# Overflow pass of the expert stage: branch threshold on all five engines, and pacing of the dropped-row scatters

A Trainium2 kernel in raw Bass, reviewed for correctness before it was run.

## The reference

~~~python
import numpy as np
import jax
import jax.numpy as jnp
def _softmax(x, axis=-1):
    return jax.nn.softmax(x, axis=axis)
def _gelu(x):
    return jax.nn.gelu(x, approximate=True)
def _silu(x):
    return jax.nn.silu(x)
def _sigmoid(x):
    return jax.nn.sigmoid(x)
def _layernorm(x, axis=-1, eps=1e-05):
    m = jnp.mean(x, axis=axis, keepdims=True)
    v = jnp.var(x, axis=axis, keepdims=True)
    return (x - m) / jnp.sqrt(v + eps)
def _scatter_add(tgt, idx, src, axis=0):
    return tgt.at[idx].add(src)
def _segment_sum(src, seg, n):
    return jax.ops.segment_sum(src, seg, n)
kernel_name = 'mk_gps_d1_gnn_r8_c30f04'
def setup_inputs(seed: int=0):
    np.random.seed(seed)
    _w = jnp.asarray
    def _rec_inputs():
        import jax
        import jax.numpy as jnp
        _gk = jax.random.key(seed)
        x = -0.0002117 + 1 * jax.random.normal(jax.random.fold_in(_gk, 1), (1250, 512), jnp.float32)
        src = jax.random.randint(jax.random.fold_in(_gk, 2), (20000,), 0, 1250, jnp.int32)
        dst = jnp.minimum((1250 * jax.random.uniform(jax.random.fold_in(_gk, 3), (20000,)) ** 2.0).astype(jnp.int32), 9999)
        _o = jnp.argsort(dst, stable=True)
        src = src[_o]
        dst = dst[_o]
        return (x, src, dst)
    x, src, dst = _rec_inputs()
    def _L0_gnn_setup():
        import jax, jax.numpy as jnp
        import numpy as np
        BN_EPS = 1e-05
        def batch_norm(h, gamma, beta):
            mu = jnp.mean(h, axis=0)
            var = jnp.var(h, axis=0)
            return (h - mu) * jax.lax.rsqrt(var + BN_EPS) * gamma + beta
        key = jax.random.key(seed)
        ks = jax.random.split(key, 6)
        N, E, dim = (6250, 200000, 512)
        hidden = dim * 2
        x = jax.random.normal(ks[0], (N, dim), dtype=jnp.float32)
        edge_index = jax.random.randint(ks[1], (2, E), 0, N, dtype=jnp.int64)
        s1 = 1.0 / np.sqrt(dim)
        s2 = 1.0 / np.sqrt(hidden)
        return {'x': x, 'edge_index': edge_index, 'eps': jnp.float32(0.0), 'W1': jax.random.uniform(ks[2], (dim, hidden), jnp.float32, -s1, s1), 'b1': jnp.zeros((hidden,), jnp.float32), 'g1': jnp.ones((hidden,), jnp.float32), 'be1': jnp.zeros((hidden,), jnp.float32), 'W2': jax.random.uniform(ks[3], (hidden, dim), jnp.float32, -s2, s2), 'b2': jnp.zeros((dim,), jnp.float32), 'g2': jnp.ones((dim,), jnp.float32), 'be2': jnp.zeros((dim,), jnp.float32)}
    _L0_gnn_all = _L0_gnn_setup()
    _L0_gnn_in = {k: v for k, v in _L0_gnn_all.items() if k in ('eps', 'W1', 'b1', 'g1', 'be1', 'W2', 'b2', 'g2', 'be2')}
    del _L0_gnn_all
    def _L0_mix_setup():
        import jax, jax.numpy as jnp
        import numpy as np
        B, S, DM = (4, 1024, 512)
        H = 8
        D = DM // H
        def _feature_map(t):
            return jax.nn.elu(t) + 1.0
        key = jax.random.key(seed)
        ks = jax.random.split(key, 9)
        s = 1.0 / np.sqrt(DM)
        x = jax.random.normal(ks[0], (B, S, DM), dtype=jnp.float32)
        Wq = jax.random.normal(ks[1], (DM, DM), dtype=jnp.float32) * s
        bq = jnp.zeros((DM,), dtype=jnp.float32)
        Wk = jax.random.normal(ks[2], (DM, DM), dtype=jnp.float32) * s
        bk = jnp.zeros((DM,), dtype=jnp.float32)
        Wv = jax.random.normal(ks[3], (DM, DM), dtype=jnp.float32) * s
        bv = jnp.zeros((DM,), dtype=jnp.float32)
        Wp = jax.random.normal(ks[4], (DM, DM), dtype=jnp.float32) * s
        bp = jnp.zeros((DM,), dtype=jnp.float32)
        return {'x': x, 'Wq': Wq, 'bq': bq, 'Wk': Wk, 'bk': bk, 'Wv': Wv, 'bv': bv, 'Wp': Wp, 'bp': bp}
    _L0_mix_all = _L0_mix_setup()
    _L0_mix_in = {k: v for k, v in _L0_mix_all.items() if k in ('Wq', 'bq', 'Wk', 'bk', 'Wv', 'bv', 'Wp', 'bp')}
    del _L0_mix_all
    def _L0_ffn_setup():
        import jax, jax.numpy as jnp
        import numpy as np
        K_ACTIVE = 2
        CAP_FACTOR = 4
        def _route(x, hash_proj, k):
            logits = jnp.einsum('td,hde->hte', x, hash_proj)
            cand = jnp.argmax(logits, axis=-1)
            scores = jnp.take_along_axis(logits, cand[..., None], axis=-1)[..., 0]
            cand_t = cand.T
            scores_t = scores.T
            top_s, top_i = jax.lax.top_k(scores_t, k)
            sel = jnp.take_along_axis(cand_t, top_i, axis=1)
            return sel
        def _moe(x, sel, W1, W2):
            T, d = x.shape
            E = W1.shape[0]
            k = sel.shape[1]
            C = CAP_FACTOR * T * k // E
            se = sel.reshape(-1)
            oh = jax.nn.one_hot(se, E, dtype=jnp.int32)
            pos = jnp.take_along_axis(jnp.cumsum(oh, axis=0) - 1, se[:, None], axis=1)[:, 0]
            keep = pos < C
            posc = jnp.where(keep, pos, 0)
            xr = jnp.repeat(x, k, axis=0)
            xr = jnp.where(keep[:, None], xr, 0.0)
            buf = jnp.zeros((E, C, d), x.dtype).at[se, posc].add(xr)
            h = jax.nn.gelu(jnp.einsum('ecd,edf->ecf', buf, W1), approximate=False)
            y = jnp.einsum('ecf,efd->ecd', h, W2)
            out = y[se, posc] * keep[:, None].astype(x.dtype)
            return out.reshape(T, k, d)
        key = jax.random.key(seed)
        k1, k2, k3, k4 = jax.random.split(key, 4)
        B, S, D, F, E, H = (4, 256, 512, 256, 64, 4)
        hidden_states = jax.random.normal(k1, (B, S, D), dtype=jnp.float32)
        hash_proj = jax.random.normal(k2, (H, D, E), dtype=jnp.float32)
        W1 = jax.random.normal(k3, (E, D, F), dtype=jnp.float32) * (1.0 / np.sqrt(D))
        W2 = jax.random.normal(k4, (E, F, D), dtype=jnp.float32) * (1.0 / np.sqrt(F))
        return {'hidden_states': hidden_states, 'hash_proj': hash_proj, 'W1': W1, 'W2': W2}
    _L0_ffn_all = _L0_ffn_setup()
    _L0_ffn_in = {k: v for k, v in _L0_ffn_all.items() if k in ('hash_proj', 'W1', 'W2')}
    del _L0_ffn_all
    return {'x': x, 'src': src, 'dst': dst, 'L0_gnn_eps': _L0_gnn_in['eps'], 'L0_gnn_W1': _L0_gnn_in['W1'], 'L0_gnn_b1': _L0_gnn_in['b1'], 'L0_gnn_g1': _L0_gnn_in['g1'], 'L0_gnn_be1': _L0_gnn_in['be1'], 'L0_gnn_W2': _L0_gnn_in['W2'], 'L0_gnn_b2': _L0_gnn_in['b2'], 'L0_gnn_g2': _L0_gnn_in['g2'], 'L0_gnn_be2': _L0_gnn_in['be2'], 'L0_mix_Wq': _L0_mix_in['Wq'], 'L0_mix_bq': _L0_mix_in['bq'], 'L0_mix_Wk': _L0_mix_in['Wk'], 'L0_mix_bk': _L0_mix_in['bk'], 'L0_mix_Wv': _L0_mix_in['Wv'], 'L0_mix_bv': _L0_mix_in['bv'], 'L0_mix_Wp': _L0_mix_in['Wp'], 'L0_mix_bp': _L0_mix_in['bp'], 'L0_ffn_hash_proj': _L0_ffn_in['hash_proj'], 'L0_ffn_W1': _L0_ffn_in['W1'], 'L0_ffn_W2': _L0_ffn_in['W2']}
def reference(x, src, dst, L0_gnn_eps, L0_gnn_W1, L0_gnn_b1, L0_gnn_g1, L0_gnn_be1, L0_gnn_W2, L0_gnn_b2, L0_gnn_g2, L0_gnn_be2, L0_mix_Wq, L0_mix_bq, L0_mix_Wk, L0_mix_bk, L0_mix_Wv, L0_mix_bv, L0_mix_Wp, L0_mix_bp, L0_ffn_hash_proj, L0_ffn_W1, L0_ffn_W2):
    import jax
    import jax.numpy as jnp
    def _L0_gnn_ref(x, edge_index, eps, W1, b1, g1, be1, W2, b2, g2, be2):
        import jax, jax.numpy as jnp
        import numpy as np
        BN_EPS = 1e-05
        def batch_norm(h, gamma, beta):
            mu = jnp.mean(h, axis=0)
            var = jnp.var(h, axis=0)
            return (h - mu) * jax.lax.rsqrt(var + BN_EPS) * gamma + beta
        N = x.shape[0]
        src, dst = (edge_index[0], edge_index[1])
        agg = jax.ops.segment_sum(x[src], dst, num_segments=N)
        h = (1.0 + eps) * x + agg
        h = jax.nn.relu(batch_norm(h @ W1 + b1, g1, be1))
        h = h @ W2 + b2
        h = jax.nn.relu(batch_norm(h, g2, be2))
        return x + h
    def _L0_mix_ref(x, Wq, bq, Wk, bk, Wv, bv, Wp, bp):
        import jax, jax.numpy as jnp
        import numpy as np
        B, S, DM = (4, 1024, 512)
        H = 8
        D = DM // H
        def _feature_map(t):
            return jax.nn.elu(t) + 1.0
        b, s, _ = x.shape
        q = _feature_map(x @ Wq + bq).reshape(b, s, H, D)
        k = _feature_map(x @ Wk + bk).reshape(b, s, H, D)
        v = (x @ Wv + bv).reshape(b, s, H, D)
        kv = jnp.einsum('bshd,bshe->bhde', k, v)
        z = 1.0 / jnp.einsum('bshd,bhd->bsh', q, k.sum(axis=1))
        out = jnp.einsum('bshd,bhde,bsh->bshe', q, kv, z)
        out = out.reshape(b, s, H * D)
        return out @ Wp + bp
    def _L0_ffn_ref(hidden_states, hash_proj, W1, W2):
        import jax, jax.numpy as jnp
        import numpy as np
        K_ACTIVE = 2
        CAP_FACTOR = 4
        def _route(x, hash_proj, k):
            logits = jnp.einsum('td,hde->hte', x, hash_proj)
            cand = jnp.argmax(logits, axis=-1)
            scores = jnp.take_along_axis(logits, cand[..., None], axis=-1)[..., 0]
            cand_t = cand.T
            scores_t = scores.T
            top_s, top_i = jax.lax.top_k(scores_t, k)
            sel = jnp.take_along_axis(cand_t, top_i, axis=1)
            return sel
        def _moe(x, sel, W1, W2):
            T, d = x.shape
            E = W1.shape[0]
            k = sel.shape[1]
            C = CAP_FACTOR * T * k // E
            se = sel.reshape(-1)
            oh = jax.nn.one_hot(se, E, dtype=jnp.int32)
            pos = jnp.take_along_axis(jnp.cumsum(oh, axis=0) - 1, se[:, None], axis=1)[:, 0]
            keep = pos < C
            posc = jnp.where(keep, pos, 0)
            xr = jnp.repeat(x, k, axis=0)
            xr = jnp.where(keep[:, None], xr, 0.0)
            buf = jnp.zeros((E, C, d), x.dtype).at[se, posc].add(xr)
            h = jax.nn.gelu(jnp.einsum('ecd,edf->ecf', buf, W1), approximate=False)
            y = jnp.einsum('ecf,efd->ecd', h, W2)
            out = y[se, posc] * keep[:, None].astype(x.dtype)
            return out.reshape(T, k, d)
        B, S, D = hidden_states.shape
        x = hidden_states.reshape(B * S, D)
        sel = _route(x, hash_proj, K_ACTIVE)
        expert_outputs = _moe(x, sel, W1, W2)
        out = expert_outputs.mean(axis=1)
        return out.reshape(B, S, D)
    edge_index = jnp.stack([src, dst])
    xn = _layernorm(x, axis=-1)
    x = x + _L0_gnn_ref(xn, edge_index, L0_gnn_eps, L0_gnn_W1, L0_gnn_b1, L0_gnn_g1, L0_gnn_be1, L0_gnn_W2, L0_gnn_b2, L0_gnn_g2, L0_gnn_be2) + _L0_mix_ref(xn[None], L0_mix_Wq, L0_mix_bq, L0_mix_Wk, L0_mix_bk, L0_mix_Wv, L0_mix_bv, L0_mix_Wp, L0_mix_bp)[0]
    x = x + _L0_ffn_ref(_layernorm(x, axis=-1)[None], L0_ffn_hash_proj, L0_ffn_W1, L0_ffn_W2)[0]
    return x
_drawn_inputs = setup_inputs
def setup_inputs(seed=0):
    import zlib
    import numpy as np
    out = dict(_drawn_inputs(seed))
    spreads = {'L0_gnn_b1': (0.0, 2.0),
     'L0_gnn_g1': (1.0, 0.2),
     'L0_gnn_be1': (0.0, 0.1),
     'L0_gnn_b2': (0.0, 2.0),
     'L0_gnn_g2': (1.0, 0.2),
     'L0_gnn_be2': (0.0, 0.1),
     'L0_mix_bq': (0.0, 2.0),
     'L0_mix_bk': (0.0, 2.0),
     'L0_mix_bv': (0.0, 0.1),
     'L0_mix_bp': (0.0, 0.1)}
    factors = {'L0_mix_Wq': 12.218, 'L0_mix_Wk': 3.862}
    for name, (base, spread) in spreads.items():
        noise = np.random.default_rng([zlib.crc32(name.encode()), seed]).standard_normal(out[name].shape)
        drawn = base * np.exp(spread * noise) if base else spread * noise
        out[name] = jnp.asarray(drawn.astype(out[name].dtype))
    for name, factor in factors.items():
        out[name] = (out[name] * factor).astype(out[name].dtype)
    return out
~~~

## The kernel before

This version passed the check below.

Parts that the change does not touch are left out, as marked.

~~~python
import concourse.bass as bass
from concourse import mybir
from contextlib import ExitStack
import math
F32 = mybir.dt.float32
I32 = mybir.dt.int32
U32 = mybir.dt.uint32
BF16 = mybir.dt.bfloat16
F16 = mybir.dt.float16
F32R = mybir.dt.float32r
ALU = mybir.AluOpType
ACT = mybir.ActivationFunctionType
AX = mybir.AxisListType
N = 1250
NT = 10
D = 512
HID = 1024
NE = 20000
ET = 157
WIN = 28
WMAX, KSLOT = 44, 960
OHG = 4
SPREAD = 15
BATCH = [(0, 1), (1, 3), (3, 6), (6, 10)]
ROOTS = 2
NEWTON = 14
NX, NY = 5, 4
CH = [(0, 418), (418, 416), (834, 416)]
NEXP = 64
CAP = 156
FILL = 13
# ... lines 32 to 50 left out
GRP = edge_groups()
NG = len(GRP)
# ... lines 53 to 134 left out
LATE = 3
GROUPS = [(0, 4), (4, 8), (8, NT)]
XAT_AFTER = [[], [0], [1, 2], [3]]
ARGMAX = [(0, 3), (3, 5), (5, 7), (7, 9), (9, NT)]
# ... lines 139 to 147 left out
def bank_plan(order):
# ... lines 149 to 194 left out
    for key in keys:
        fill(key, nb % 8)
        nb += 1
    for key in ("below0", "below1", "slots", "most"):
        fill(key, nb % 8)
        nb += 1
# ... lines 201 to 218 left out
def gnn_mix_moe(nc, x_in, edg_in, chk_in, wcol_in, low_in, w1g, w2g, wqkvp, hp_in, vec_in, brow_in, cst_in, we_in, out):
    xn_d = nc.dram_tensor("xn_rows", [N, D], F32, kind="Internal").ap()
    xx_d = nc.dram_tensor("xx_rows", [N, D], F32, kind="Internal").ap()
    y_d = nc.dram_tensor("y_rows", [2 * N, D], F32, kind="Internal").ap()
    with ExitStack() as ctx:
        def sb(name, shape, dt=F32):
            return ctx.enter_context(nc.sbuf_tensor(name, shape, dt))
        def sem(name):
            return ctx.enter_context(nc.semaphore("s_" + name))
        mm, transpose = nc.tensor.matmul, nc.tensor.transpose
        V, A, G = nc.vector, nc.scalar, nc.gpsimd
        SPLIT, END = 20240, 44204
        cuts = [0, 5000, 10000, SPLIT, 27896, 32896, 36992, END]
        with ExitStack() as names:
            ROUND = [names.enter_context(nc.sbuf_tensor(f"ROUND_{q}", [128, cuts[q + 1] - cuts[q]], F32R))
# ... lines 234 to 243 left out
        XA = sb("XA", [128, NT, D])
        CST = sb("CST", [128, 743])
        VEC = sb("VEC", [128, 45])
        XG4 = sb("XG4", [128, D])
        KSUM = sb("KSUM", [128, D])
        KVB = sb("KVB", [128, 4, 128])
        KSB = sb("KSB", [128, 4, 128])
        EXTRA = sb("EXTRA", [128, 4096])
        KS32 = by(EXTRA[:, 2048:2176], 4)
        EDG = by(EXTRA[:, 2176:2176 + 2 * ET].bitcast(I32), 2)
        LOROW = sb("LOROW", [1, NG], I32)
        FLAG = sb("FLAG", [1, 4])
        FLAGI = sb("FLAGI", [1, 4], I32)
        EST = sb("EST", [128, 4])
        DC = sb("DC", [128, 2])
        IC = sb("IC", [128, 2], I32)
        ST = sb("ST", [128, NT, 6])
        MV = sb("MV", [128, NT, 2])
        RR = sb("RR", [128, NT])
        NM = sb("NM", [128, NT])
        RP1 = sb("RP1", [128, NT])
        BST = sb("BST", [128, 2, 3, 6])
        BMV = sb("BMV", [128, 2, 8])
        NEG1 = sb("NEG1", [128, 1])
        BQ1 = sb("BQ1", [128, 4])
        OPE = sb("OPE", [128, 1])
        EPS = sb("EPS", [128, 1])
        TRIB = sb("TRIB", [128, 128], BF16)
        ONEB = sb("ONEB", [128, 128], BF16)
        TIDX = sb("TIDX", [128, 32], I32)
        SCIDX = sb("SCIDX", [128, 32], I32)
        PS = ctx.enter_context(nc.psum_tensor("PS", [128, 8, 512], F32))
        IDN = CST[:, 0:128]
        TRI = CST[:, 128:256]
        IOTA = CST[:, 256:544]
        BD = CST[:, 544:672]
        VAL = CST[:, 672:682]
        AID = CST[:, 682:702]
        ONE = CST[:, 742:743]
# ... lines 283 to 286 left out
        XT, HTL, HTH = by(big(XT0, 5000), 4), by(rounded(XT0, 5000), 4), by(rounded(XT0 + 5000, 5000), 4)
        HTHf = HTH.bitcast(F32)
        XN, XNL, XNH = by(big(XN0, 5120), NT), by(rounded(XN0, 5120), NT), by(rounded(XN0 + 5120, 5120), NT)
        XNHf, XNLf = XNH.bitcast(F32), XNL.bitcast(F32)
        AT16 = by(big(AT0, 6250).bitcast(F16), NT)
        ATR = [rounded(AT0 + 6400 + 418 * s, 418) for s in range(3)]
        QT = by(big(QT0, 5000), 4)
        QZL, QZH = by(rounded(QT0, 5000), 4), by(rounded(RW0, 5000), 4)
        QZHf = QZH.bitcast(F32)
        GTS = by(big(KK0, 2048), 4)
        TMP = by(big(TM0, 2048), 4)
        WV = by(big(TM0, 2048), 4)
        WK, WQ = by(big(RW0, 2048), 4), by(big(RW0 + 2048, 2048), 4)
        PHI = [TMP[:, 0, :], TMP[:, 2, :], big(KK0, 512), big(KK0 + 512, 512)]
        BK, BP = big(BR0, 512), KSB[:, :, :].rearrange("p r e -> p (r e)")
        KEYOH = by(big(XT0 + 5000, OHG * KSLOT // 2).bitcast(F16), OHG)
        SRCOH = big(XT0 + 7240, OHG * 256).bitcast(F16).rearrange("p (g m w) -> p g m w", g=OHG, m=4)
        KEYF, SMF, NSM = (big(XT0 + 8264 + ET * q, ET) for q in range(3))
        IOTA16 = big(XT0 + 5000 + OHG * KSLOT // 2, NT * WMAX // 2).bitcast(F16)
        DIF = by(big(XT0 + 8884, 512).bitcast(F16), 8)
        WP = by(big(OH0, 2048), 4)
        CHK, WCOL = by(big(QT0 + 4100, 2 * ET).bitcast(I32), 2), big(QT0 + 4100 + 3 * ET, ET)
        NWV = by(big(QT0 + 4900, 16), 4)
        SELB = big(XT0 + 9868, 128)
        KBI, REL, ORD = (big(XT0 + 9396 + ET * q, ET) for q in range(3))
        FRWi = big(QT0 + 4100 + 2 * ET, ET)[0:1, :].bitcast(I32)
        ZR = [XG4[:, 0:418], KVB[:, :, :].rearrange("p r e -> p (r e)")[:, 0:418], XG4[:, 0:418]]
        ML, MH = by(rounded(AT0, 2048), 4), by(rounded(AT0 + 2048, 2048), 4)
# ... lines 315 to 325 left out
        HPX = by(big(XT0 + 5000, 1028), 4)
        HP = HPX[:, :, 0:256]
        ZERO = KVB[:, :, :].rearrange("p r e -> p (r e)")
        XNF = XN
        GXW = big(TM0, 512)
        OHW = big(TM0 + 512, 256)
        IOTAW = IOTA[:, 0:250]
        TM2 = by(big(41088, 2048), 4)
        RB = big(43136, 1024)
        RT = big(XT0, 4608)
        LG = big(41232, 2560).rearrange("p (a e) -> p a e", a=4 * NT)
        WIN1, WIN2 = (big(43792 + 160 * q, 160).rearrange("p (i a b) -> p i a b", i=NT, a=4) for q in range(2))
        IOTB, REV = big(44112, 32).bitcast(BF16), big(44144, 32).bitcast(BF16)
        AHL = big(44176, 20).bitcast(BF16)
        AHI, ALO = AHL[:, 0:20], AHL[:, 20:40]
# ... lines 341 to 345 left out
        IOTAQ = scr(64).bitcast(F16)
        BEFORE = scr(16).rearrange("p (a b) -> p a b", a=4)
        SAME = scr(20)
        MX, IR, RANK = scr(40), scr(40), scr(40)
        PICK = scr(80).rearrange("p (i k h) -> p i k h", i=NT, k=2)
        REST = scr(20)
        SEL = scr(10).bitcast(BF16)
        SELI, ODDI = scr(20).bitcast(I32), scr(20).bitcast(I32)
        ODD, SIGN, BASE, PAIR = scr(20), scr(20), scr(20), scr(20)
        RAW, POSf, QS = scr(20), scr(20), scr(20)
        NM2, RSTD, VHX, SQX = scr(NT), scr(32), scr(32), scr(32)
        BSX = scr(12).rearrange("p (j a) -> p j a", j=2)
        MVX = scr(4).rearrange("p (j a) -> p j a", j=2)
        SHX, NWT = scr(2).bitcast(I32), scr(2)
        FIRST = scr(1)
        QP = scr(10).bitcast(F16)
        OHS = scr(320).bitcast(BF16).rearrange("p (i e) -> p i e", i=NT)
        EQB = scr(768).bitcast(BF16).rearrange("p (a e) -> p a e", e=NEXP)
        OHE = RT[:, 0:640].bitcast(BF16).rearrange("p (i k e) -> p i k e", i=NT, k=2)
        PRD = RT[:, 640:1920].rearrange("p (i k e) -> p i k e", i=NT, k=2)
        LQ = RT[:, 1920:3200].bitcast(BF16).rearrange("p (a q) -> p a q", a=20)
        RP, RPH, RPL = (RT[:, 3200 + 320 * q:3520 + 320 * q].bitcast(BF16).rearrange("p (a r) -> p a r", a=20)
                        for q in range(3))
        VIDX = RT[:, 4200:4264].rearrange("p (a r) -> p a r", a=2)
        XG = [TM2[:, 0, :], TM2[:, 1, :], TM2[:, 2, :], XG4[:, :], big(4608, D)]
        HG = S1[:, 900:1412].rearrange("p (s d) -> p s d", s=2)
        SQUARE = S1[:, 1412:1924]
        HT = TM2[:, 3, :].rearrange("p (s d) -> p s d", s=2)
        XTT = [a[:, :, :].rearrange("p r e -> p (r e)") for a in (KSB, KVB)]
        YS = [RB[:, 0:512], RB[:, 512:1024], KSUM[:, :], big(4096, D)]
        YL = big(20240, 10240).rearrange("p (i a d) -> p i a d", i=NT, a=2)
        HOT = by(rounded(KK0, 1250 * LATE), LATE)
        YHI, YLO = (by(rounded(36992 + 512 * LATE * q, 512 * LATE), LATE) for q in range(2))
        LTK, LTQ = big(32800, LATE), by(big(32800 + LATE, 5 * LATE), LATE)
# ... lines 380 to 385 left out
        PARTED = [(big(5120, 768), 0), (big(32528, 256), 768), (XA[:, 8:10, :].rearrange("p i d -> p (i d)"), 1024)]
        NR = len(ring) + 1
        NPR = (NR + 1) // 2
        SPLIT_W = range(NR, NR + 6)
# ... lines 390 to 415 left out
        (s_pool, s_key, s_dif, s_oh, s_soa, s_sod, s_koh, s_st, s_sq, s_rr, s_xn, s_xh, s_xl, s_res0, s_ke,
         s_phi, s_ksum, s_g, s_ope, s_qe, s_q, s_atr, s_agg, s_hth, s_htl, s_qz, s_qzl,
         s_kvt, s_mh) = (
            sem(n) for n in ("pool", "key", "dif", "oh", "soa", "sod", "koh", "st", "sq", "rr", "xn", "xh", "xl", "res0",
                             "ke", "phi", "ksum", "g", "ope", "qe", "q", "atr",
                             "agg", "hth", "htl", "qz", "qzl", "kvt", "mh"))
        s_hot, s_xz, s_nwt = sem("hot"), sem("xz"), sem("nwt")
        (s_link, s_w1h, s_w1s, s_w2s, s_nv, s_ns, s_nb, s_relu, s_h1h, s_h1s, s_xst, s_rstd, s_nm, s_sel, s_par, s_lgz, s_ohs, s_lq,
         s_tidx, s_res, s_most) = (
            sem(n) for n in ("link", "w1h", "w1s", "w2s", "nv", "ns", "nb", "relu", "h1h", "h1s", "xst", "rstd", "nm", "sel",
                             "par", "lgz", "ohs", "lq", "tidx", "res", "most"))
        fu = {n: sem("fu_" + n) for n in
              ("load", "idx", "w", "row", "xt", "xc", "up", "gelu", "down", "yc", "sc", "xg", "ys", "hid", "dve", "tab", "end", "nrm", "fin", "drop", "dy")}
        ra = {n: sem("ra_" + n) for n in ("one", "sum", "end", "x", "t", "u", "s")}
        ra.update({n: fu[n] for n in ("idx", "row", "dve")})
        M2 = CAP - 64
        EX = big(20240, 2048)
# ... lines 433 to 438 left out
        XRAW = big(26660, D)[0:M2, :]
        DROP, DIDX = big(27172, 20), big(27192, 20).bitcast(I32)
        IT, IS = big(26640, 1)[0:M2, :].bitcast(I32), big(26641, 1)[0:M2, :].bitcast(I32)
        DSTC, SRCC = EDG[:, 1, :], EDG[:, 0, :]
        NKEY = {"key": 1, "bad": 2, "flag": 3}
        TILES = [0] + [t + m for t, m, _ in GRP]
        SRC_ON_ACT = [g % 3 != 0 for g in range(NG)]
        def stored(sems, last, n):
            return [(sems[q % n], 16 * (q // n + 1)) for q in range(max(0, last - n + 1), last + 1)]
        LAST = [(31 - LATE - q) // NY + 1 for q in range(NY)]
# ... lines 449 to 458 left out
        def tensor(pe):
# ... lines 460 to 468 left out
            for step in order:
# ... lines 470 to 591 left out
                elif kind == "wide":
                    pe.wait_ge(s_key, NKEY["flag"])
                    far = pe.value_load(FLAGI[0:1, 0:1], min_val=0, max_val=2000)
                    with pe.If(far >= WIN):
                        wide_pe(pe)
                elif kind == "m":
# ... lines 598 to 709 left out
            ins.then_inc(full[b], 1)
            b, use = at_of("most")
            pe.wait_ge(moved[b], use - 1)
            pe.wait_ge(s_most, 1)
# ... lines 714 to 729 left out
                    if r == 31:
                        pe.wait_ge(sd_half, 32)
                    else:
                        pe.wait_ge(sd_we[r % NPR], landed(r))
                    for k in range(4):
                        for j in range(2):
                            ins = mm(PS[64 * j:64 * j + 64, b, 0:256], XTT[s][:, 128 * k + 64 * j:128 * k + 64 * j + 64],
                                     weights(2 * r + j, 256 * k, 256), start=(k == 0), stop=(k == 3))
                elif kind == "hid":
                    bu, uu = at_of(("up", r))
                    pe.wait_ge(moved[bu], uu)
                    for f2 in range(2):
                        ins = transpose(PS[:, b, 128 * f2:128 * f2 + 128], HG[:, s, 128 * f2:128 * f2 + 128], IDN)
                else:
                    bh, uh = at_of(("hid", r))
                    pe.wait_ge(moved[bh], uh)
                    if r == 31:
                        pe.wait_ge(sd_we[r % NPR], landed(r))
                    for f2 in range(2):
                        for j in range(2):
                            ins = mm(PS[64 * j:64 * j + 64, b, :], HT[:, s, 128 * f2 + 64 * j:128 * f2 + 64 * j + 64],
                                     weights(2 * r + j, 1024 + 512 * f2, 512), start=(f2 == 0), stop=(f2 == 1))
                ins.then_inc(full[b], 1)
            pe.wait_ge(s_res, 1)
            most = pe.value_load(FLAGI[0:1, 1:2], min_val=0, max_val=2 * N)
            with pe.If(most >= 64):
                end_of_experts(pe)
                full_pe(pe)
            for i in range(NT + 1):
                for j, ts in ((i, range(LATE - 1)), (i - 1, range(LATE - 1, LATE))):
                    if 0 <= j < NT:
                        n, (b, use) = rows(j), at_of(("fin", j))
                        for t in ts:
                            if t == 0 and j < 8:
                                pe.wait_ge(moved[b], use - 1)
                            elif t == 0:
                                pe.wait_ge(s_res, 1 + j - 8 + 1)
                            if j == 0:
                                pe.wait_ge(s_hot, t + 1)
                                bd, ud = at_of(("down", 32 - LATE + t))
                                pe.wait_ge(moved[bd], ud)
                            mm(PS[0:n, b, :], HOT[:, t, 128 * j:128 * j + n], YHI[:, t, :], start=(t == 0), stop=False)
                            ins = mm(PS[0:n, b, :], HOT[:, t, 128 * j:128 * j + n], YLO[:, t, :], start=False,
                                     stop=(t == LATE - 1))
                        if j < i:
                            ins.then_inc(full[b], 1)
        def vector(dve):
            done = [0]
            def link(ins):
                done[0] += 1
                ins.then_inc(s_link, 1)
# ... lines 781 to 786 left out
            for step in order:
# ... lines 788 to 950 left out
                elif kind == "widev":
                    dve.wait_ge(s_key, NKEY["flag"])
                    dve.wait_ge(s_htl, 12)
                    far = dve.value_load(FLAGI[0:1, 0:1], min_val=0, max_val=2000)
                    with dve.If(far >= WIN):
                        wide_dve(dve)
                elif kind == "ml":
# ... lines 958 to 1106 left out
            V.tensor_scalar(TIDX[:, :], SCIDX[:, :], 1, None, ALU.arith_shift_right).then_inc(s_tidx, 1)
            b, use = at_of("most")
            dve.wait_ge(full[b], use)
            V.tensor_reduce(FLAG[0:1, 1:2], PS[0:1, b, 0:128], AX.X, ALU.max).then_inc(moved[b], 1)
# ... lines 1111 to 1134 left out
                    if r % 2 == 1 and r // 2 + 1 < 16:
                        root(r // 2 + 1)
                elif kind == "down":
                    dve.wait_ge(full[b], use)
                    t = r - (32 - LATE)
                    if r >= NY:
                        dve.wait_ge(sd_ys[r % NY], 16 * min(r // NY, LAST[r % NY]))
                    if t >= 0:
                        link(V.tensor_tensor(YS[r % NY], PS[:, b, :], XG[r % NX], ALU.add))
                        link(V.tensor_scalar(YHI[:, t, :], YS[r % NY], 0.5, None, ALU.mult))
                        V.scalar_tensor_tensor(YLO[:, t, :], YS[r % NY], 0.5, YHI.bitcast(F32)[:, t, :], ALU.mult,
                                               ALU.subtract).then_inc(moved[b], 1)
                    else:
                        V.tensor_tensor(YS[r % NY], PS[:, b, :], XG[r % NX], ALU.add).then_inc(moved[b], 1)
                    if r == 31 - 2 * LATE:
                        link(V.tensor_copy(LTK, TIDX[:, 32 - LATE:32]))
                        link(V.scalar_tensor_tensor(LTQ, IOTA[:, 0:5].unsqueeze(1).broadcast_to([128, LATE, 5]), -250.0,
                                                    LTK.unsqueeze(2).broadcast_to([128, LATE, 5]), ALU.mult, ALU.add))
                    if 32 - 2 * LATE <= r < 32 - LATE:
                        t = r - (32 - 2 * LATE)
                        V.tensor_tensor(HOT[:, t, :].rearrange("p (q w) -> p q w", q=5),
                                        IOTA[:, 0:250].unsqueeze(1).broadcast_to([128, 5, 250]),
                                        LTQ[:, t, :].unsqueeze(2).broadcast_to([128, 5, 250]), ALU.is_equal).then_inc(s_hot, 1)
            dve.wait_ge(s_res, 1)
            most = dve.value_load(FLAGI[0:1, 1:2], min_val=0, max_val=2 * N)
            with dve.If(most >= 64):
                end_of_experts(dve)
                full_dve(dve)
            dve.wait_ge(s_nm, NT)
            link(V.tensor_scalar(NM2, NM[:, :], -2.0, None, ALU.mult))
            for i in range(NT + 1):
                if i < NT:
                    n = rows(i)
                    dve.wait_ge(sd_row[i], 32)
                    done[0] += 1
                    V.scalar_tensor_tensor(YL[0:n, i, 0, :], YL[0:n, i, 0, :], NM2[0:n, i:i + 1], YL[0:n, i, 1, :], ALU.add,
                                           ALU.add).then_inc(s_link, 1)
                if i > 0:
                    n, (b, use) = rows(i - 1), at_of(("fin", i - 1))
                    y = YL[0:n, i - 1, 0, :]
                    dve.wait_ge(full[b], use)
                    dve.wait_ge(s_link, done[0] - (1 if i < NT else 0))
                    V.scalar_tensor_tensor(y, y, 0.5, PS[0:n, b, :], ALU.mult, ALU.add).then_inc(s_res, 1)
        def scalar(act):
            act.dma_start(CST[:, :], cst_in[:, 0:743]).then_inc(sd_cst, 16)
            act.dma_start(WK, wqkvp[0].rearrange("(k p) n -> p k n", p=128)).then_inc(sd_w["k"], 16)
            act.dma_start(VEC[:, :], vec_in[:, :]).then_inc(sd_vec, 16)
            act.dma_start(BK, brow_in[:, 0:512]).then_inc(sd_brow, 16)
            act.dma_start(BP, brow_in[:, 512:1024]).then_inc(sd_brow, 16)
            act.dma_start(SELB, cst_in[:, 743:871]).then_inc(sd_brow, 16)
            act.dma_start(WQ, wqkvp[2].rearrange("(k p) n -> p k n", p=128)).then_inc(sd_w["q"], 16)
# ... lines 1186 to 1327 left out
                    act.wait_ge(s_xst, r)
                A.activation(SQUARE, XG[r % NX], ACT.Square, accum_out=SQX[:, r:r + 1]).then_inc(s_xst, 1)
            for step in [ro[0], ro[2], ro[1], *ro[3:]]:
                kind, r, (b, use) = step[0], step[1], at_of(step)
                s = r % 2
                if kind == "tr":
                    act.wait_ge(full[b], use)
                    if r >= 2:
                        bu, uu = at_of(("up", r - 2))
                        act.wait_ge(full[bu], uu)
                    A.copy(XTT[s][:, :], PS[:, b, :]).then_inc(moved[b], 1)
                    if r == 0:
                        squares(0)
                        squares(1)
                elif kind == "up":
                    act.wait_ge(full[b], use)
                    if r >= 2:
                        bh, uh = at_of(("hid", r - 2))
                        act.wait_ge(full[bh], uh)
                    act.wait_ge(s_rstd, r // 2 + 1)
                    A.activation(HG[:, s, :], PS[:, b, 0:256], ACT.Gelu, scale=RSTD[:, r:r + 1]).then_inc(moved[b], 1)
                    if r + 2 < 32:
                        squares(r + 2)
            act.wait_ge(s_res, 1)
            most = act.value_load(FLAGI[0:1, 1:2], min_val=0, max_val=2 * N)
            with act.If(most >= 64):
                end_of_experts(act)
                full_act(act)
            for i in range(NT):
                n = rows(i)
                act.wait_ge(s_res, 1 + i + 1)
                act.dma_start(out[128 * i:128 * i + n, :], YL[0:n, i, 0, :]).then_inc(sd_out, 16)
            for g, (i, e) in enumerate(GROUPS):
                act.wait_ge(sd_xx[g], 16 * (e - i))
            act.wait_ge(sd_yz, 16 * 20)
            act.wait_ge(sd_out, 16 * NT)
        def gpsimd(pool):
            G.memset(MV[:, :, :], 1.0).then_inc(s_pool, 1)
            G.memset(big(AT0, 6250), 0.0)
            G.memset(NEG1[:, :], -1.0)
            G.memset(NWV[:, 2, :], 1.5)
            G.memset(EPS[:, :], 1e-5).then_inc(s_pool, 1)
            G.memset(ONEB[:, :], 1.0).then_inc(s_pool, 1)
            G.memset(KVB[:, 0, :], 1.0).then_inc(s_pool, 1)
            for step in order:
                kind = step[0]
                if kind == "phi":
                    i, n = step[1], rows(step[1])
                    u = PHI[i % 4][0:n, :]
                    pool.wait_ge(s_phi, i + 1)
                    if i == 0:
                        G.tensor_copy(KSUM[:, :], u).then_inc(s_ksum, 1)
                    else:
                        pool.wait_ge(s_ksum, i)
                        G.tensor_tensor(KSUM[0:n, :], KSUM[0:n, :], u, ALU.add).then_inc(s_ksum, 1)
                elif kind == "nwt":
# ... lines 1384 to 1386 left out
                    def newton(ins):
                        nonlocal done
                        done += 1
                        ins.then_inc(s_nwt, 1)
                        pool.wait_ge(s_nwt, done)
                    pool.wait_ge(s_st, BATCH[step[1]][1])
                    newton(G.tensor_scalar(v, MV[:, q, 1], 0.5, 0.5e-5, ALU.mult, ALU.add))
                    newton(G.tensor_scalar(y.bitcast(I32), v.bitcast(I32), -0.5, float(0x5f3759df - 2 ** 22), ALU.mult, ALU.add))
# ... lines 1395 to 1399 left out
                elif kind == "wide":
                    pool.wait_ge(s_key, NKEY["flag"])
                    far = pool.value_load(FLAGI[0:1, 0:1], min_val=0, max_val=2000)
                    with pool.If(far >= WIN):
                        wide_pool(pool)
            b, use = at_of(("m", 3))
            pool.wait_ge(full[b], use)
            G.memset(ZERO, 0.0).then_inc(s_pool, 1)
            G.memset(XG4[:, 128:512], 0.0)
            G.memset(XG4[:, 0:128], 1.0 / D).then_inc(s_pool, 1)
            b, use = at_of(("h1", 7, 2))
            pool.wait_ge(full[b], use)
            G.memset(HPX[:, :, 256:257], -1.0 / D).then_inc(s_pool, 1)
            def gather_pair(r):
# ... lines 1414 to 1416 left out
            def scatter_pair(r):
                b, use = at_of(("down", r))
                pool.wait_ge(moved[b], use)
                G.indirect_dma_start(out=y_d[:, :], out_offset=bass.IndirectOffsetOnAxis(ap=SCIDX[:, r:r + 1], axis=0),
                                     in_=YS[r % NY], in_offset=None, bounds_check=2 * N - 1,
                                     oob_is_err=False).then_inc(sd_ys[r % NY], 16)
            step = [0]
            def chain(ins):
                step[0] += 1
                ins.then_inc(s_par, 1)
                pool.wait_ge(s_par, step[0])
            pool.wait_ge(s_sel, 4)
            chain(G.tensor_copy(ODD, ODDI))
            chain(G.tensor_scalar(SIGN, ODD, -2.0, 1.0, ALU.mult, ALU.add))
            chain(G.tensor_tensor(BASE, SAME, SIGN, ALU.mult))
            chain(G.tensor_tensor(BASE, BASE, ODD, ALU.subtract))
            pool.wait_ge(s_sel, 5)
            chain(G.tensor_tensor(RPH, RP, AHI.unsqueeze(2).broadcast_to([128, 20, 32]), ALU.mult))
            chain(G.tensor_tensor(RPL, RP, ALO.unsqueeze(2).broadcast_to([128, 20, 32]), ALU.mult))
            pool.wait_ge(s_tidx, 1)
            for g, (i, e) in enumerate(GROUPS):
                pool.wait_ge(sd_xx[g], 16 * (e - i))
            b, use = at_of("slots")
            pool.wait_ge(full[b], use)
            for r in range(NX):
                gather_pair(r)
            b, use = at_of("slots")
            pool.wait_ge(moved[b], use)
            pool.wait_ge(sd_yz, 16 * 20)
            for r in range(32):
                if r + NX < 32:
                    b, use = at_of(("down", r))
                    pool.wait_ge(moved[b], use)
                    late = r + NX - (32 - LATE)
                    if late >= 0:
                        G.memset(XG[r % NX], 0.0).then_inc(s_xz, 1)
                        pool.wait_ge(s_xz, late + 1)
                    gather_pair(r + NX)
                if r != 1 and r - 1 <= 31 - LATE:
                    scatter_pair(max(r - 1, 0))
            pool.wait_ge(s_res, 1)
            most = pool.value_load(FLAGI[0:1, 1:2], min_val=0, max_val=2 * N)
            with pool.If(most >= 64):
                end_of_experts(pool)
                full_pool(pool)
        def sync(sp):
            def load_expert(e):
                if e % NR < NR - 1:
                    sp.dma_start(ring[e % NR], we_in[e]).then_inc(sd_we[e // 2 % NPR], 16)
                else:
                    for part, begin in PARTED:
                        sp.dma_start(part, we_in[e][:, begin:begin + part.shape[1]]).then_inc(sd_we[e // 2 % NPR], 16)
            def load_half(e, h):
                landing = sd_half if e >= 62 and h == 0 else sd_we[e // 2 % NPR]
                sp.dma_start(weights(e, 1024 * h, 1024), we_in[e][:, 1024 * h:1024 * h + 1024]).then_inc(landing, 16)
            sp.dma_start(EDG[:, :, :], edg_in.rearrange("p (a t) -> p a t", a=2)).then_inc(sd_edg, 16)
            sp.dma_start(WCOL, wcol_in[:, :]).then_inc(sd_edg, 16)
            sp.dma_start(CHK[:, 0:2, :], chk_in.rearrange("p (a t) -> p a t", a=2)).then_inc(sd_edg, 16)
            for i in range(NT):
                n = rows(i)
                sp.dma_start(XA[0:n, i, :], x_in[128 * i:128 * i + n, :]).then_inc(sd_row[i], 16)
                if i == 2:
                    sp.dma_start(LOROW[:, :], low_in[:, 0:NG]).then_inc(sd_edg, 16)
                    sp.dma_start(FRWi, low_in[:, NG:NG + ET]).then_inc(sd_edg, 16)
            sp.wait_ge(s_q, 12)
            sp.dma_start(WV, wqkvp[1].rearrange("(k p) n -> p k n", p=128)).then_inc(sd_w["v"], 16)
            sp.wait_ge(s_key, NKEY["flag"])
            for b, use in plan["agg", 2]:
                sp.wait_ge(full[b], use)
            far = sp.value_load(FLAGI[0:1, 0:1], min_val=0, max_val=2000)
            with sp.If(far >= WIN):
                wide_sp(sp)
            sp.dma_start(big(XN0, 4096), w1g[:, :]).then_inc(sd_w1, 16)
# ... lines 1490 to 1523 left out
                if e in SPLIT_W:
                    b, use = at_of(("up", pair))
                    sp.wait_ge(full[b], use)
                    load_half(e, 0)
                    load_half(e + 1, 0)
                b, use = at_of(("down", pair))
                sp.wait_ge(full[b], use)
                if e in SPLIT_W:
                    load_half(e, 1)
                    load_half(e + 1, 1)
                else:
                    load_expert(e)
                    load_expert(e + 1)
            b, use = at_of(("down", (61 - NR) // 2))
            sp.wait_ge(full[b], use)
            load_expert(61)
            load_half(62, 0)
            b, use = at_of(("down", (63 - NR) // 2))
            sp.wait_ge(full[b], use)
            load_half(63, 0)
            for h in range(1, 2):
                for e in range(62, 64):
                    load_half(e, h)
            sp.wait_ge(s_res, 1)
            most = sp.value_load(FLAGI[0:1, 1:2], min_val=0, max_val=2 * N)
            with sp.If(most >= 64):
                end_of_experts(sp)
                full_sp(sp)
            for sm, value in stored(sd_ys, 31 - LATE, NY):
                sp.wait_ge(sm, value)
            for i in range(NT):
                n = rows(i)
                sp.dma_start(YL[0:n, i, :, :], yv[128 * i:128 * i + n, :, :]).then_inc(sd_row[i], 16)
        def wide_dve(eng):
            n = [0]
            def link(ins):
                n[0] += 1
                ins.then_inc(ra["dve"], 1)
                eng.wait_ge(ra["dve"], n[0])
            for i in range(NT):
                m = rows(i)
                V.tensor_tensor(XNF[0:m, i, :], XNLf[0:m, i, :], XNHf[0:m, i, :], ALU.add).then_inc(ra["x"], 1)
            for i in range(NT):
                m = rows(i)
                pv = PS[:, 4 + i % 2, :].rearrange("p (k n) -> p k n", k=4)[:, :, 0:m]
                eng.wait_ge(ra["t"], i + 1)
                V.tensor_scalar(XT[:, :, 128 * i:128 * i + m], pv, OPE[:, 0:1], None, ALU.mult).then_inc(ra["u"], 1)
            eng.wait_ge(ra["u"], NT)
            with eng.Fori(0, ET) as i:
                n[0] = 0
                link(V.tensor_copy(DC[:, 0:1], DSTC[:, bass.ds(i, 1)]))
# ... lines 1575 to 1596 left out
        def wide_pool(eng):
            eng.wait_ge(ra["s"], 16 * NT)
            with eng.Fori(0, ET):
                eng.wait_ge(ra["idx"], 1)
                eng.sem_clear(ra["idx"])
# ... lines 1602 to 1604 left out
        def wide_pe(eng):
# ... lines 1606 to 1613 left out
            eng.wait_ge(ra["u"], NT)
            with eng.Fori(0, ET):
                eng.wait_ge(ra["row"], 1)
                eng.sem_clear(ra["row"])
# ... lines 1618 to 1629 left out
        def full_dve(eng):
# ... lines 1631 to 1652 left out
            eng.sem_clear(fu["dve"])
            with eng.Fori(0, NEXP) as e:
                n[0] = 0
                link(V.tensor_copy(IT, T2[:, bass.ds(e, 1)]))
# ... lines 1657 to 1663 left out
                link(V.bn_aggr(MVX[0:M2, 0, :], BSX[0:M2, 0, :]))
                v, y, sh, t = VHX[0:M2, 0:1], RSTD[0:M2, 0:1], SHX[0:M2, 0:1], NWT[0:M2, 0:1]
                link(V.tensor_scalar(v, MVX[0:M2, 0, 1:2], 1e-5, 0.5, ALU.add, ALU.mult))
                link(V.tensor_scalar(sh, v.bitcast(I32), 1, None, ALU.arith_shift_right))
                link(V.tensor_scalar(y.bitcast(I32), sh, -1.0, float(0x5f3759df - 2 ** 22 - 2 ** 31), ALU.mult, ALU.add))
                for q in range(3):
                    link(V.tensor_tensor(t, y, y, ALU.mult))
                    link(V.tensor_tensor(t, t, v, ALU.mult))
                    link(V.scalar_tensor_tensor(y, t, 1.5, y, ALU.subtract, ALU.mult))
                link(V.tensor_copy(XRAW, XG[0][0:M2, :]))
                eng.sem_clear(fu["dve"])
                V.tensor_scalar(XG[0][0:M2, :], XG[0][0:M2, :], y, None, ALU.mult).then_inc(fu["nrm"], 1)
                take(eng, "xt", 1)
                V.tensor_copy(XTT[0][:, :].rearrange("p (k n) -> p k n", k=4)[:, :, 0:M2],
                              PS[:, 0, :].rearrange("p (k n) -> p k n", k=4)[:, :, 0:M2]).then_inc(fu["xc"], 1)
                take(eng, "down", 1)
                V.tensor_tensor(YS[0][0:M2, :], PS[0:M2, 4, :], XRAW, ALU.add).then_inc(fu["yc"], 1)
                take(eng, "sc", 1)
            V.memset(DC[:, 0:1], 0.0).then_inc(fu["fin"], 1)
            V.memset(DC[:, 1:2], 0.0).then_inc(fu["end"], 1)
        def full_pool(eng):
            eng.wait_ge(fu["drop"], 1)
            eng.wait_ge(sd_xal, 64)
            for q in range(20):
                n = rows(q // 2)
                if q >= 8:
                    eng.wait_ge(fu["dy"], 16 * (q - 7))
                G.indirect_dma_start(out=y_d[:, :], out_offset=bass.IndirectOffsetOnAxis(ap=DIDX[0:n, q:q + 1], axis=0),
                                     in_=XA[0:n, q // 2, :], in_offset=None, bounds_check=2 * N - 1,
                                     oob_is_err=False).then_inc(fu["dy"], 16)
            with eng.Fori(0, NEXP):
                take(eng, "idx", 1)
                G.indirect_dma_start(out=XG[0][0:M2, :], out_offset=None, in_=xx_d[:, :],
                                     in_offset=bass.IndirectOffsetOnAxis(ap=IT, axis=0)).then_inc(fu["xg"], 16)
                eng.drain().then_inc(fu["row"], 1)
                take(eng, "yc", 1)
                G.indirect_dma_start(out=y_d[:, :], out_offset=bass.IndirectOffsetOnAxis(ap=IS, axis=0),
                                     in_=YS[0][0:M2, :], in_offset=None, bounds_check=2 * N - 1,
                                     oob_is_err=False).then_inc(fu["ys"], 16)
                eng.drain().then_inc(fu["sc"], 1)
        def full_sp(eng):
            for q in range(2):
                eng.dma_start(XA[:, 4 * q:4 * q + 4, :],
                              xx_d[512 * q:512 * q + 512, :].rearrange("(i p) d -> p i d", p=128)).then_inc(sd_xal, 16)
            for i in (8, 9):
                eng.dma_start(XA[0:rows(i), i, :], xx_d[128 * i:128 * i + rows(i), :]).then_inc(sd_xal, 16)
            with eng.Fori(0, NEXP) as e:
                take(eng, "load", 1)
                eng.dma_start(EX[:, :], we_in[bass.ds(e, 1), :, :].rearrange("a p n -> (a p) n")).then_inc(fu["w"], 16)
            take(eng, "end", 1)
            eng.wait_ge(fu["dy"], 16 * 20)
        def full_act(eng):
            with eng.Fori(0, NEXP):
                take(eng, "gelu", 1)
                A.activation(HT[:, 0, 0:2 * M2], PS[:, 2, 0:2 * M2], ACT.Gelu).then_inc(fu["hid"], 1)
        def full_pe(eng):
# ... lines 1720 to 1722 left out
            last.then_inc(fu["up"], 1)
            with eng.Fori(0, NEXP):
                take(eng, "nrm", 1)
                for k in range(4):
# ... lines 1727 to 1765 left out
def kernel(**inputs):
# ... lines 1767 to 1805 left out
    for name, a in arrays.items():
        a = np.ascontiguousarray(a)
        ins[f"in_{name}"] = a
        args.append(nc.dram_tensor(f"in_{name}", a.shape, _mybir.dt.from_np(a.dtype), kind="ExternalInput").ap())
    out = nc.dram_tensor("out_0", (N, D), _mybir.dt.float32, kind="ExternalOutput").ap()
# ... lines 1811 to 1814 left out
~~~

## The change

The expert stage handles up to 64 rows per expert in its main loop and leaves slots 64 to 155 to a second pass, guarded by `most`, the largest slot used in any expert (counted from 0). The change lowers the guard from 64 to 1 on every engine, so the second pass runs on ordinary inputs and its result is compared with the reference. It also lets the 20 scatters for pairs over capacity be issued back to back, with one completion wait on `fu["dy"]` at the end. The output should be unchanged, because unused overflow slots write nothing.

~~~diff
--- before.py
+++ after.py
@@ -751,9 +751,9 @@
                                      weights(2 * r + j, 1024 + 512 * f2, 512), start=(f2 == 0), stop=(f2 == 1))
                 ins.then_inc(full[b], 1)
             pe.wait_ge(s_res, 1)
             most = pe.value_load(FLAGI[0:1, 1:2], min_val=0, max_val=2 * N)
-            with pe.If(most >= 64):
+            with pe.If(most >= 1):
                 end_of_experts(pe)
                 full_pe(pe)
             for i in range(NT + 1):
                 for j, ts in ((i, range(LATE - 1)), (i - 1, range(LATE - 1, LATE))):
@@ -1156,9 +1156,9 @@
                                         IOTA[:, 0:250].unsqueeze(1).broadcast_to([128, 5, 250]),
                                         LTQ[:, t, :].unsqueeze(2).broadcast_to([128, 5, 250]), ALU.is_equal).then_inc(s_hot, 1)
             dve.wait_ge(s_res, 1)
             most = dve.value_load(FLAGI[0:1, 1:2], min_val=0, max_val=2 * N)
-            with dve.If(most >= 64):
+            with dve.If(most >= 1):
                 end_of_experts(dve)
                 full_dve(dve)
             dve.wait_ge(s_nm, NT)
             link(V.tensor_scalar(NM2, NM[:, :], -2.0, None, ALU.mult))
@@ -1349,9 +1349,9 @@
                     if r + 2 < 32:
                         squares(r + 2)
             act.wait_ge(s_res, 1)
             most = act.value_load(FLAGI[0:1, 1:2], min_val=0, max_val=2 * N)
-            with act.If(most >= 64):
+            with act.If(most >= 1):
                 end_of_experts(act)
                 full_act(act)
             for i in range(NT):
                 n = rows(i)
@@ -1455,9 +1455,9 @@
                 if r != 1 and r - 1 <= 31 - LATE:
                     scatter_pair(max(r - 1, 0))
             pool.wait_ge(s_res, 1)
             most = pool.value_load(FLAGI[0:1, 1:2], min_val=0, max_val=2 * N)
-            with pool.If(most >= 64):
+            with pool.If(most >= 1):
                 end_of_experts(pool)
                 full_pool(pool)
         def sync(sp):
             def load_expert(e):
@@ -1545,9 +1545,9 @@
                 for e in range(62, 64):
                     load_half(e, h)
             sp.wait_ge(s_res, 1)
             most = sp.value_load(FLAGI[0:1, 1:2], min_val=0, max_val=2 * N)
-            with sp.If(most >= 64):
+            with sp.If(most >= 1):
                 end_of_experts(sp)
                 full_sp(sp)
             for sm, value in stored(sd_ys, 31 - LATE, NY):
                 sp.wait_ge(sm, value)
@@ -1685,10 +1685,8 @@
             eng.wait_ge(fu["drop"], 1)
             eng.wait_ge(sd_xal, 64)
             for q in range(20):
                 n = rows(q // 2)
-                if q >= 8:
-                    eng.wait_ge(fu["dy"], 16 * (q - 7))
                 G.indirect_dma_start(out=y_d[:, :], out_offset=bass.IndirectOffsetOnAxis(ap=DIDX[0:n, q:q + 1], axis=0),
                                      in_=XA[0:n, q // 2, :], in_offset=None, bounds_check=2 * N - 1,
                                      oob_is_err=False).then_inc(fu["dy"], 16)
             with eng.Fori(0, NEXP):
~~~

## The check

The check is the build for the chip, then a run in the instruction-level simulator with its race detector on. The run must end, and the outputs must be finite and agree with the reference within bounds. The ways it can end:

A. it passes
B. a data race: two accesses to the same memory (SBUF, PSUM or DRAM) that nothing orders, a PSUM bank conflict among them
C. a semaphore race: a wait that different increments can meet, or an increment or clear that is not ordered with a wait and can change what the wait sees
D. deadlock or hang: instructions wait on each other for ever, whether the build finds the cycle, the simulator stops, or the run times out
E. NaN or inf turns up in an output or on the way
F. wrong values: finite, but they differ from the reference by more than the check allows
G. a read of memory that was never written or still holds another tile's data, or an access out of bounds
H. the build refuses the kernel: no space, an operand or instruction that the hardware rules do not allow, or a check of the builder such as low-precision accumulation
I. the chip stops the program with an error

## The review, before the run

**What the change exercises.** `most` is the largest slot used in any expert, counted from 0. There are 2·1250 = 2500 pairs over 64 experts, about 39 each, so `most >= 1` always holds. `end_of_experts` and all five `full_*` routines now run. Under the old guard an ordinary load would skip them, so the earlier pass says little about this code.

**Branch agreement.** All five engines load `FLAGI[0:1, 1:2]` after `wait_ge(s_res, 1)`, and all five comparisons change together. No engine can enter the pass alone.

**The removed wait.** With `wait_ge(fu["dy"], 16 * (q - 7))`, eight scatters were in flight on one semaphore when a partial count was tested. The DMA page of the Trainium skill warns that increments of a later transfer can fill such a count. Run as before, that line would invite a semaphore race.
- The only remaining wait is `eng.wait_ge(fu["dy"], 16 * 20)` in `full_sp`. 20 scatters × 16 = 320, so only the full total meets it.
- The wait protected no buffer. Each `q` reads its own column of `DIDX` and rows of `XA[0:n, q // 2, :]`, which are not rewritten while the scatters run.
- The 20 scatters, of at most 128 rows each and 2500 rows in all, are now issued with no `wait_ge` between them. No shown code sets a limit below that.

**XA reload.** `full_sp` issues 2 + 2 loads, which give 64 on `sd_xal`, and `full_pool` waits for 64. `xx_d` is complete because Pool waited on every `sd_xx[g]` before the gathers that feed the expert matmuls. `XA[:, 8:10]` also serves as weight storage through `PARTED`, so its reuse depends on `end_of_experts`, which is not shown.

**Loop handshakes, 64 trips.** These assume that `take` waits and then clears.
- Pool clears `idx` before it raises `row`, and clears `yc` before it raises `sc`.
- The vector engine raises `nrm`, takes `xt`, raises `xc`, takes `down`, raises `yc` and takes `sc`.
- ACT takes `gelu` and raises `hid`.
- Each clear precedes the next increment through this chain. `fu["dve"]` is raised, waited and cleared by one engine.

**After the loop.** `fin` and `end` follow the last `take(eng, "sc", 1)`. SP loads `YL` only after `end` and all of `dy`, so overwriting the `EX`, `IT`, `XRAW` and `DIDX` area inside `YL` is ordered. The final PE matmuls reuse banks 0, 2 and 4, and presumably wait for `fin`; that line is hidden.

**Live data.** The final sums need `YHI` and `YLO` (36992 to 40064), `HOT`, and `NM`. The visible scratch of the pass includes 20240–22288, 26640–27212, `XG[0]`, `HT`, `XTT[0]` and `YS[0]`. The placed buffers do not overlap `YHI`/`YLO`, and `HOT` sits at `KK0`, apparently a separate region.

**Empty slots.** The scatter by `IS` has `bounds_check=2 * N - 1, oob_is_err=False`, so sentinel rows are skipped. The gather by `IT` does not pass `oob_is_err=False`, so its empty entries must be valid rows. Any real overflow leaves most experts without overflow rows, so the table must already cater for empty entries. `T2` itself is hidden.

**Least trusted place.** The loop scatter increments `fu["ys"]`, but the visible handshake on the way to `end` is `eng.drain().then_inc(fu["sc"], 1)`. No visible line waits on `ys` before `YS[0]` is rewritten or `y_d` is read. If a drain does not cover a Pool DMA's completion and nothing hidden does, this is a data race. Two things soften it. The wide path signals through `row` in a similar way. With no expert load above 64, these scatters also skip every row. The gather likewise needs a wait on `xg` or an explicit drain that covers it.

**Numerics.** With no load above 64 the pass should add nothing to `y_d`, so the values should match the earlier version.

The removal looks like the repair needed to run this branch under the race detector, and the visible counts close.

Chances: A 56%, B 15%, C 8%, D 7%, E 2%, F 4%, G 4%, H 2%, I 2%.

Forecast: A

## The result

The version passed the check.

## An earlier try

An earlier version of this change failed with a semaphore race:

~~~text
SemaphoreRace: Pool (I-742) waits for semaphore $239 s_fu_dy >= 16, which can be met by Pool (I-718) (incremented it to 16) and also by Pool (I-739) (incremented it to 128): on hardware the wait may pass after either.
~~~

From that version to this one:

~~~diff
--- before.py
+++ after.py
@@ -1680,20 +1680,18 @@
                 V.tensor_tensor(YS[0][0:M2, :], PS[0:M2, 4, :], XRAW, ALU.add).then_inc(fu["yc"], 1)
                 take(eng, "sc", 1)
             V.memset(DC[:, 0:1], 0.0).then_inc(fu["fin"], 1)
             V.memset(DC[:, 1:2], 0.0).then_inc(fu["end"], 1)
         def full_pool(eng):
             eng.wait_ge(fu["drop"], 1)
             eng.wait_ge(sd_xal, 64)
             for q in range(20):
                 n = rows(q // 2)
-                if q >= 8:
-                    eng.wait_ge(fu["dy"], 16 * (q - 7))
                 G.indirect_dma_start(out=y_d[:, :], out_offset=bass.IndirectOffsetOnAxis(ap=DIDX[0:n, q:q + 1], axis=0),
                                      in_=XA[0:n, q // 2, :], in_offset=None, bounds_check=2 * N - 1,
                                      oob_is_err=False).then_inc(fu["dy"], 16)
             with eng.Fori(0, NEXP):
                 take(eng, "idx", 1)
                 G.indirect_dma_start(out=XG[0][0:M2, :], out_offset=None, in_=xx_d[:, :],
                                      in_offset=bass.IndirectOffsetOnAxis(ap=IT, axis=0)).then_inc(fu["xg"], 16)
                 eng.drain().then_inc(fu["row"], 1)
                 take(eng, "yc", 1)
~~~

## Which parts matter

Each of these was run through the same check:

- the change without its part at lines 755 to 755 (from `with pe.If(most >= 64):`) of the kernel before: deadlocked ("DeadlockException: Deadlock detected! / simulate(): machine quiescent with 33 timeline(s) still parked — deadlock: /   core 0 I-1943: parked on SemWait { wait: SyncWait { sync_type: semaphore, id: 226, ant_name: Some("s_fu_gelu"), wait_mode: sem_ge_imm, wait_value: Some(1), wait_reg: None }, receive_overhead_ns: 4 }")
- the change without its part at lines 1160 to 1160 (from `with dve.If(most >= 64):`) of the kernel before: deadlocked ("DeadlockException: Deadlock detected! / simulate(): machine quiescent with 7 timeline(s) still parked — deadlock: /   core 0 I-1943: parked on SemWait { wait: SyncWait { sync_type: semaphore, id: 226, ant_name: Some("s_fu_gelu"), wait_mode: sem_ge_imm, wait_value: Some(1), wait_reg: None }, receive_overhead_ns: 4 }")
- the change without its part at lines 1689 to 1690 (from `if q >= 8:`) of the kernel before: failed with a semaphore race ("SemaphoreRace: Pool (I-742) waits for semaphore $239 s_fu_dy >= 16, which can be met by Pool (I-718) (incremented it to 16) and also by Pool (I-739) (incremented it to 128): on hardware the wait may pass after either.")

## Why

The three runs with a part left out and the earlier try decide most of this.

**The pacing wait.** The earlier try kept `eng.wait_ge(fu["dy"], 16 * (q - 7))` and failed with a semaphore race. Each scatter adds 16, so the increment to 16 is that of q = 0 and the one to 128 is that of q = 7. The wait for 16 is that of q = 8, where 16 · (8 − 7) = 16. At that point eight scatters may be in flight on one semaphore. As the Trainium skill's "DMA: Bandwidth & Descriptors" explains, a DMA's 16 arrives as separate increments from engines that finish independently, so a partial total does not say which transfer has landed. Restoring only these two lines in the present version gives the same message.

Without the wait, the printed code tests `fu["dy"]` only in `full_sp`, with `eng.wait_ge(fu["dy"], 16 * 20)`. Twenty scatters give 320, so only the whole total meets it.

**What the wait did not protect.** Each scatter reads its own `DIDX` column and tile `q // 2` of the loaded `XA` rows, which two scatters share. No printed line in the loop rewrites either. `DIDX` lies inside `YL`, but SP waits for 320 in `full_sp`, ahead of `sp.dma_start(YL[0:n, i, :, :], ...)` in its own order. The checker found no access that needed the pacing.

**The guards.** They must change together. With PE left at 64, the run deadlocked with `s_fu_gelu` parked at 1. The only printed wait on it is `take(eng, "gelu", 1)`, the first step of each trip in `full_act`. ACT entered its branch and PE did not. The increment of `gelu` is not printed, but the run shows that it does not come when PE skips its branch.

With the vector engine left at 64, ACT parked at the same wait. Here PE does enter, and its loop opens with `take(eng, "nrm", 1)`. The printed increment of `nrm` is the `V.tensor_scalar(XG[0][0:M2, :], ...)` in `full_dve`, which was skipped. So PE probably stops at `nrm` or earlier and ACT waits behind it; the message names only ACT's wait. Leaving ACT, Pool or SP at 64 was not run.

**What the guard runs also show.** Since a guard of 64 made PE skip its branch while others entered at 1, `most` is at least 1 and below 64 on these inputs. The earlier kernel therefore never entered this pass in its check.

**Not settled.**
- With `most` below 64, slots 64 to 155 hold no pairs and nothing should exceed `CAP`. The run tests the control flow, the buffers and the empty entries. It does not test a real overflow row or a really dropped row.
- What orders the expert scatter on `fu["ys"]` before `YS[0]` is rewritten is not clear: `eng.drain().then_inc(fu["sc"], 1)` or a line left out. The detector raised nothing.
- The contents of `DIDX`, `T2` and `end_of_experts` are not printed, so how empty entries are made is unknown.

## On a chip

A simulator pass leaves open whether `eng.drain()` on Pool covers the landing of the indirect DMA issued before it; the Trainium skill's DMA page gives the full completion count as the ordering a kernel author has, and the wait on `fu["ys"]`, if there is one, is not printed. Whether 20 unpaced scatters fit the Pool queue's descriptor space is also open: the hang page lists too many descriptors on that queue as a cause of hangs, and no line shown counts them.

## The review in hindsight

The forecast was right. The deciding step was the reading of the removed line: "eight scatters were in flight on one semaphore when a partial count was tested", followed by the count "20 scatters × 16 = 320, so only the full total meets it". The earlier try failed on that wait with that cause, and the restored lines fail the same way.

The inference that "an ordinary load would skip" the pass rested on the mean of about 39, not on the maximum. The deadlock with PE's guard at 64 confirms it: `most` was below 64.

The doubt about `fu["ys"]` was fair, and the run raised nothing there, though it does not show what, if anything, orders those scatters.

One visible aliasing went unmentioned: `ra.update({n: fu[n] for n in ("idx", "row", "dve")})` makes the wide path and this pass share three semaphores. "fu["dve"] is raised, waited and cleared by one engine" is still true, but counts left over in `idx` and `row` from the wide path were not considered. Nothing shown says whether the wide branch ran.

## What to carry to other kernels

When a rarely taken branch is forced on, treat its whole body as new code: an earlier pass may never have entered it. Look for waits that pace several DMAs in flight on one semaphore by a partial count; either wait for the full total, as here, or give each in-flight slot its own semaphore, and before dropping the pacing check what it protected: buffers that are reused, and space in the queue. Change the guard on every engine that takes part, since one engine left behind can remove increments on which the others wait. Then ask what data the forced branch really processed, because empty work tests the handshakes and not the arithmetic.
